# Pairwise dot products of the DLRM tower: four samples per matmul, with ScalarE evacuation, a new sample order and resized buffers

A Trainium2 kernel in raw Bass, reviewed for correctness before it was run.

## The reference

~~~python
import numpy as np
import jax
import jax.numpy as jnp
def _softmax(x, axis=-1):
    return jax.nn.softmax(x, axis=axis)
def _gelu(x):
    return jax.nn.gelu(x, approximate=True)
def _silu(x):
    return jax.nn.silu(x)
def _sigmoid(x):
    return jax.nn.sigmoid(x)
def _layernorm(x, axis=-1, eps=1e-05):
    m = jnp.mean(x, axis=axis, keepdims=True)
    v = jnp.var(x, axis=axis, keepdims=True)
    return (x - m) / jnp.sqrt(v + eps)
def _scatter_add(tgt, idx, src, axis=0):
    return tgt.at[idx].add(src)
def _segment_sum(src, seg, n):
    return jax.ops.segment_sum(src, seg, n)
kernel_name = 'mk_dlrm_tower_d1_rec_r8_786a94'
def setup_inputs(seed: int=0):
    np.random.seed(seed)
    _w = jnp.asarray
    def _rec_inputs():
        import jax
        import jax.numpy as jnp
        _tk = jax.random.key(seed)
        dense_ctx = jax.random.normal(jax.random.fold_in(_tk, 190), (2048, 16), jnp.float32)
        ids = jnp.stack([jax.random.randint(jax.random.fold_in(_tk, 200 + f), (2048,), 0, v, jnp.int32) for f, v in enumerate([12500, 12500, 125000, 12500, 1000, 1250, 1250, 12500, 1250, 12500, 1250, 1250, 12500, 1000, 1250, 12500, 1250, 12500, 1000, 1000, 1250, 1000, 1000, 1000, 1250, 1250, 1250])], axis=1)
        tbl_0 = 0.05 * jax.random.normal(jax.random.fold_in(_tk, 500 + 0), (12500, 128), jnp.float32)
        tbl_1 = 0.05 * jax.random.normal(jax.random.fold_in(_tk, 500 + 1), (12500, 128), jnp.float32)
        tbl_2 = 0.05 * jax.random.normal(jax.random.fold_in(_tk, 500 + 2), (125000, 128), jnp.float32)
        tbl_3 = 0.05 * jax.random.normal(jax.random.fold_in(_tk, 500 + 3), (12500, 128), jnp.float32)
        tbl_4 = 0.05 * jax.random.normal(jax.random.fold_in(_tk, 500 + 4), (1000, 128), jnp.float32)
        tbl_5 = 0.05 * jax.random.normal(jax.random.fold_in(_tk, 500 + 5), (1250, 128), jnp.float32)
        tbl_6 = 0.05 * jax.random.normal(jax.random.fold_in(_tk, 500 + 6), (1250, 128), jnp.float32)
        tbl_7 = 0.05 * jax.random.normal(jax.random.fold_in(_tk, 500 + 7), (12500, 128), jnp.float32)
        tbl_8 = 0.05 * jax.random.normal(jax.random.fold_in(_tk, 500 + 8), (1250, 128), jnp.float32)
        tbl_9 = 0.05 * jax.random.normal(jax.random.fold_in(_tk, 500 + 9), (12500, 128), jnp.float32)
        tbl_10 = 0.05 * jax.random.normal(jax.random.fold_in(_tk, 500 + 10), (1250, 128), jnp.float32)
        tbl_11 = 0.05 * jax.random.normal(jax.random.fold_in(_tk, 500 + 11), (1250, 128), jnp.float32)
        tbl_12 = 0.05 * jax.random.normal(jax.random.fold_in(_tk, 500 + 12), (12500, 128), jnp.float32)
        tbl_13 = 0.05 * jax.random.normal(jax.random.fold_in(_tk, 500 + 13), (1000, 128), jnp.float32)
        tbl_14 = 0.05 * jax.random.normal(jax.random.fold_in(_tk, 500 + 14), (1250, 128), jnp.float32)
        tbl_15 = 0.05 * jax.random.normal(jax.random.fold_in(_tk, 500 + 15), (12500, 128), jnp.float32)
        tbl_16 = 0.05 * jax.random.normal(jax.random.fold_in(_tk, 500 + 16), (1250, 128), jnp.float32)
        tbl_17 = 0.05 * jax.random.normal(jax.random.fold_in(_tk, 500 + 17), (12500, 128), jnp.float32)
        tbl_18 = 0.05 * jax.random.normal(jax.random.fold_in(_tk, 500 + 18), (1000, 128), jnp.float32)
        tbl_19 = 0.05 * jax.random.normal(jax.random.fold_in(_tk, 500 + 19), (1000, 128), jnp.float32)
        tbl_20 = 0.05 * jax.random.normal(jax.random.fold_in(_tk, 500 + 20), (1250, 128), jnp.float32)
        tbl_21 = 0.05 * jax.random.normal(jax.random.fold_in(_tk, 500 + 21), (1000, 128), jnp.float32)
        tbl_22 = 0.05 * jax.random.normal(jax.random.fold_in(_tk, 500 + 22), (1000, 128), jnp.float32)
        tbl_23 = 0.05 * jax.random.normal(jax.random.fold_in(_tk, 500 + 23), (1000, 128), jnp.float32)
        tbl_24 = 0.05 * jax.random.normal(jax.random.fold_in(_tk, 500 + 24), (1250, 128), jnp.float32)
        tbl_25 = 0.05 * jax.random.normal(jax.random.fold_in(_tk, 500 + 25), (1250, 128), jnp.float32)
        tbl_26 = 0.05 * jax.random.normal(jax.random.fold_in(_tk, 500 + 26), (1250, 128), jnp.float32)
        _rk = jax.random.fold_in(_tk, 7)
        W_top1 = 0.0521996 * jax.random.normal(jax.random.fold_in(_tk, 801), (367, 512), jnp.float32)
        W_top2 = 0.0441942 * jax.random.normal(jax.random.fold_in(_tk, 802), (512, 256), jnp.float32)
        W_top3 = 0.0625 * jax.random.normal(jax.random.fold_in(_tk, 803), (256, 1), jnp.float32)
        b_top1 = jnp.zeros((512,), jnp.float32)
        b_top2 = jnp.zeros((256,), jnp.float32)
        return (dense_ctx, ids, tbl_0, tbl_1, tbl_2, tbl_3, tbl_4, tbl_5, tbl_6, tbl_7, tbl_8, tbl_9, tbl_10, tbl_11, tbl_12, tbl_13, tbl_14, tbl_15, tbl_16, tbl_17, tbl_18, tbl_19, tbl_20, tbl_21, tbl_22, tbl_23, tbl_24, tbl_25, tbl_26, W_top1, b_top1, W_top2, b_top2, W_top3)
    dense_ctx, ids, tbl_0, tbl_1, tbl_2, tbl_3, tbl_4, tbl_5, tbl_6, tbl_7, tbl_8, tbl_9, tbl_10, tbl_11, tbl_12, tbl_13, tbl_14, tbl_15, tbl_16, tbl_17, tbl_18, tbl_19, tbl_20, tbl_21, tbl_22, tbl_23, tbl_24, tbl_25, tbl_26, W_top1, b_top1, W_top2, b_top2, W_top3 = _rec_inputs()
    def _L0_rec_setup():
        import jax, jax.numpy as jnp
        import numpy as np
        def _tri_indices(num_feas):
            return np.array([i * num_feas + j for j in range(1, num_feas) for i in range(j)], dtype=np.int32)
        key = jax.random.key(seed)
        batch, num_feas, embed_dim = (2048, 27, 128)
        inputs = jax.random.normal(key, (batch, num_feas, embed_dim), dtype=jnp.float32)
        return {'inputs': inputs, 'num_feas': num_feas}
    _L0_rec_all = _L0_rec_setup()
    _L0_rec_in = {k: v for k, v in _L0_rec_all.items() if k in ()}
    del _L0_rec_all
    return {'dense_ctx': dense_ctx, 'ids': ids, 'tbl_0': tbl_0, 'tbl_1': tbl_1, 'tbl_2': tbl_2, 'tbl_3': tbl_3, 'tbl_4': tbl_4, 'tbl_5': tbl_5, 'tbl_6': tbl_6, 'tbl_7': tbl_7, 'tbl_8': tbl_8, 'tbl_9': tbl_9, 'tbl_10': tbl_10, 'tbl_11': tbl_11, 'tbl_12': tbl_12, 'tbl_13': tbl_13, 'tbl_14': tbl_14, 'tbl_15': tbl_15, 'tbl_16': tbl_16, 'tbl_17': tbl_17, 'tbl_18': tbl_18, 'tbl_19': tbl_19, 'tbl_20': tbl_20, 'tbl_21': tbl_21, 'tbl_22': tbl_22, 'tbl_23': tbl_23, 'tbl_24': tbl_24, 'tbl_25': tbl_25, 'tbl_26': tbl_26, 'W_top1': W_top1, 'b_top1': b_top1, 'W_top2': W_top2, 'b_top2': b_top2, 'W_top3': W_top3}
def reference(dense_ctx, ids, tbl_0, tbl_1, tbl_2, tbl_3, tbl_4, tbl_5, tbl_6, tbl_7, tbl_8, tbl_9, tbl_10, tbl_11, tbl_12, tbl_13, tbl_14, tbl_15, tbl_16, tbl_17, tbl_18, tbl_19, tbl_20, tbl_21, tbl_22, tbl_23, tbl_24, tbl_25, tbl_26, W_top1, b_top1, W_top2, b_top2, W_top3):
    import jax
    import jax.numpy as jnp
    def _L0_rec_ref(inputs, num_feas):
        import jax, jax.numpy as jnp
        import numpy as np
        def _tri_indices(num_feas):
            return np.array([i * num_feas + j for j in range(1, num_feas) for i in range(j)], dtype=np.int32)
        dot = jnp.einsum('bnd,bmd->bnm', inputs, inputs)
        idx = jnp.asarray(_tri_indices(num_feas))
        flat = dot.reshape(inputs.shape[0], num_feas * num_feas)
        return flat[:, idx]
    e = jnp.stack([tbl_0[ids[:, 0]], tbl_1[ids[:, 1]], tbl_2[ids[:, 2]], tbl_3[ids[:, 3]], tbl_4[ids[:, 4]], tbl_5[ids[:, 5]], tbl_6[ids[:, 6]], tbl_7[ids[:, 7]], tbl_8[ids[:, 8]], tbl_9[ids[:, 9]], tbl_10[ids[:, 10]], tbl_11[ids[:, 11]], tbl_12[ids[:, 12]], tbl_13[ids[:, 13]], tbl_14[ids[:, 14]], tbl_15[ids[:, 15]], tbl_16[ids[:, 16]], tbl_17[ids[:, 17]], tbl_18[ids[:, 18]], tbl_19[ids[:, 19]], tbl_20[ids[:, 20]], tbl_21[ids[:, 21]], tbl_22[ids[:, 22]], tbl_23[ids[:, 23]], tbl_24[ids[:, 24]], tbl_25[ids[:, 25]], tbl_26[ids[:, 26]]], axis=1)
    z = _L0_rec_ref(e, 27)
    z = z.reshape(z.shape[0], -1)
    h = jnp.concatenate([z, dense_ctx], axis=1)
    h = jnp.maximum(h @ W_top1 + b_top1, 0.0)
    h = jnp.maximum(h @ W_top2 + b_top2, 0.0)
    y = h @ W_top3
    return y
_drawn_inputs = setup_inputs
def setup_inputs(seed=0):
    import zlib
    import numpy as np
    out = dict(_drawn_inputs(seed))
    spreads = {'b_top1': (0.0, 0.1), 'b_top2': (0.0, 0.1)}
    factors = {}
    for name, (base, spread) in spreads.items():
        noise = np.random.default_rng([zlib.crc32(name.encode()), seed]).standard_normal(out[name].shape)
        drawn = base * np.exp(spread * noise) if base else spread * noise
        out[name] = jnp.asarray(drawn.astype(out[name].dtype))
    for name, factor in factors.items():
        out[name] = (out[name] * factor).astype(out[name].dtype)
    return out
~~~

## The kernel before

This version passed the check below.

~~~python
from contextlib import ExitStack
import concourse.bass as bass
from concourse import mybir
P = 128
F32 = mybir.dt.float32
F32R = mybir.dt.float32r
I32 = mybir.dt.int32
ALU = mybir.AluOpType
ACT = mybir.ActivationFunctionType
ONE_HOT = (4, 13, 18, 19, 21, 22, 23)
ROWS = 125
def feature_order(feats):
    return [f for f in range(feats) if f not in ONE_HOT] + list(ONE_HOT)
def chunking(feats):
    half = (feats - 1) // 2
    per_chunk = -(-feats // 3)
    return half, per_chunk
def w1_rows(feats, dense):
    half, per_chunk = chunking(feats)
    order = feature_order(feats)
    pairs = feats * (feats - 1) // 2
    rows = []
    for i in range(feats):
        rows.append(pairs + i if i < dense else -2 if i == dense else -1)
        for k in range(1, half + 1):
            a, b = sorted((order[i], order[(i + k) % feats]))
            rows.append(b * (b - 1) // 2 + a)
    return rows
def dlrm_tower(nc, dense, idx_rows, ids_hot, tables, w1, w2, b2, w3, y):
    T, FEATS = idx_rows.shape[1:]
    D = tables[0].shape[1]
    DENSE = dense.shape[2]
    KR, KC, H1 = w1.shape
    C2 = w3.shape[1]
    H2 = C2 * P
    C1 = H1 // P
    TILE = P
    HALF, PER_CHUNK = chunking(FEATS)
    assert D == P and FEATS == 2 * HALF + 1 and KC * PER_CHUNK == FEATS and KR == PER_CHUNK * (HALF + 1)
    GATHERED = [f for f in range(FEATS) if f not in ONE_HOT]
    GF = len(GATHERED)
    O = len(ONE_HOT)
    QUAD = 4
    QUADS = -(-GF // QUAD)
    EB = 3
    HT = 2
    HALVES = T // HT
    HN = HT * TILE
    TB = 2 * HT
    PITCH = 28
    CH = [tables[f].shape[0] // ROWS for f in ONE_HOT]
    AT = [sum(CH[:o]) for o in range(O + 1)]
    GROUP = 2
    GROUPS = [c // GROUP for c in CH]
    GAT = [sum(GROUPS[:o]) for o in range(O + 1)]
    GH = GAT[O]
    SLOTS = 8
    BANKS = 3
    J = 4
    GROUPS32 = TILE // J
    PER_BANK = GROUPS32 // 2
    WRAP = HALF
    FROWS = FEATS + WRAP
    YB = 4
    assert all(tables[f].shape[0] == ROWS * c and c % GROUP == 0 for f, c in zip(ONE_HOT, CH))
    assert len(set(CH)) == 1
    SPLIT = 112
    def quad(q):
        return range(q * QUAD, min(GF, (q + 1) * QUAD))
    def plan(t):
        h, odd = divmod(t, HT)
        hots = []
        if h + 1 < HALVES:
            hots = [("hot", h + 1, o) for o in range(O * odd // HT, O * (odd + 1) // HT)]
        rest = [(kind, t - 1) for kind in ("flat", "layer1", "layer2", "layer3")] if t > 0 else []
        out = []
        for q in range(QUADS):
            out.append(("quad", t, q))
            out += hots[len(hots) * q // QUADS:len(hots) * (q + 1) // QUADS]
            out += rest[q:q + 1]
        return out
    PLANS = [plan(t) for t in range(T)]
    HOT0 = [("hot", 0, o) for o in range(O)]
    USE = {step: u for u, step in enumerate(
        HOT0 + [step for p in PLANS for step in p if step[0] in ("quad", "hot")])}
    TURNED = {step: i + 1 for i, step in enumerate(s for s in USE if s[0] == "quad")}
    def hots_of(t):
        return [step for step in PLANS[t] if step[0] == "hot"] if t < T else []
    ctx = ExitStack()
    with ctx:
        def sb(name, shape, dt=F32):
            return ctx.enter_context(nc.sbuf_tensor(name, shape, dt))
        def ps(name, shape):
            return ctx.enter_context(nc.psum_tensor(name, shape, F32))
        def sem(name):
            return ctx.enter_context(nc.semaphore(name))
        idx = sb("idx", [P, T, FEATS], I32)
        dense_sb = sb("dense_sb", [P, T, FEATS])
        emb = sb("emb", [P, EB, GF, D])
        tbl = sb("tbl", [P, 2, AT[O], D], F32R)
        ids = sb("ids", [P, 2, O, HN], I32)
        one_hot = sb("one_hot", [P, SLOTS, GROUP, HN], F32R)
        row_i = sb("row_i", [P, 1], I32)
        minus_row = sb("minus_row", [P, 1])
        embT = sb("embT", [P, TB, TILE, PITCH])
        flat = sb("flat", [P, FROWS, 32])
        pairs = sb("pairs", [P, 2, FEATS, HALF + 1])
        flatT = sb("flatT", [P, 2, KC, TILE])
        h1T = sb("h1T", [P, C1, TILE])
        h2T = sb("h2T", [P, C2, TILE])
        y_sb = sb("y_sb", [1, 2, YB * TILE])
        w1_sb = sb("w1_sb", [P, KC, H1])
        w2_sb = sb("w2_sb", [P, C1, H2])
        w3_sb = sb("w3_sb", [P, C2])
        b2_sb = sb("b2_sb", [P, C2])
        ident = sb("ident", [P, P])
        embT_feats = embT[:, :, :, :].rearrange("p t c f -> p t f c")
        raw_space = embT[:, HT:TB, :, :].rearrange("p t c f -> p (t c f)")
        raw_at = [AT[o] * D for o in range(O + 1)]
        assert raw_at[O] <= HT * TILE * PITCH
        embT_ps = [ps(f"embT_ps{i}", [P, 512]) for i in range(BANKS)]
        gram_ps = ps("gram_ps", [P, 2, 512])
        flat_ps = ps("flat_ps", [P, 512])
        h1_ps = ps("h1_ps", [P, 512])
        out_ps = ps("out_ps", [P, 512])
        def by_column(c0, c1):
            view = gram_ps[:, :, 0:PER_BANK * FEATS].rearrange("p b (g c) -> p c b g", c=FEATS)
            return view[:, c0:c1, :, :]
        def ring():
            whole = flat[:, :, :]
            return bass.AP(whole.tensor, whole.offset + 32, [list(whole.ap[0]), [33, FEATS], [32, HALF]])
        ident_zeroed = sem("ident_zeroed")
        ident_ready = sem("ident_ready")
        rows_numbered = sem("rows_numbered")
        minus_row_ready = sem("minus_row_ready")
        gram_zeroed = sem("gram_zeroed")
        ones_set = sem("ones_set")
        idx_first = sem("idx_first")
        idx_rest = sem("idx_rest")
        staged = [sem(f"staged{o}") for o in range(O)]
        high_ready = sem("high_ready")
        low_ready = sem("low_ready")
        ids_loaded = [sem(f"ids_loaded{b}") for b in range(2)]
        ids_relative = sem("ids_relative")
        hot_built = sem("hot_built")
        hot_used = sem("hot_used")
        weights_loaded = sem("weights_loaded")
        dense_loaded = sem("dense_loaded")
        gathered = [[sem(f"gathered{b}_{q}") for q in range(QUADS)] for b in range(EB)]
        turned = sem("turned")
        embT_ready = sem("embT_ready")
        dotted = sem("dotted")
        flat_filled = sem("flat_filled")
        dense_placed = sem("dense_placed")
        pairs_ready = sem("pairs_ready")
        flat_turned = sem("flat_turned")
        flatT_ready = sem("flatT_ready")
        h1_summed = sem("h1_summed")
        h1_ready = sem("h1_ready")
        h2_summed = sem("h2_summed")
        h2_ready = sem("h2_ready")
        y_summed = sem("y_summed")
        y_ready = sem("y_ready")
        y_stored = [sem(f"y_stored{b}") for b in range(2)]
        WEIGHTS = 16 * 4
        block = ctx.enter_context(nc.Block())
        def store(sp, b):
            sp.wait_ge(y_ready, YB * (b + 1))
            sp.dma_start(y[b * YB * TILE:(b + 1) * YB * TILE, :].rearrange("n a -> a n"),
                         y_sb[0:1, b % 2, :]).then_inc(y_stored[b % 2], 16)
        @block.sync
        def _(sp):
            def load_ids(h):
                if h >= 2:
                    sp.wait_ge(hot_built, GH * (h - 1))
                src = ids_hot[:, h * HN:(h + 1) * HN].unsqueeze(0).to_broadcast([P, O, HN])
                sp.dma_start(ids[:, h % 2, :, :], src).then_inc(ids_loaded[h % 2], 16)
            def load_table(o):
                rows = tables[ONE_HOT[o]].rearrange("(p c) d -> p (c d)", p=ROWS)
                for a, b in ((0, SPLIT), (SPLIT, ROWS)):
                    sp.dma_start(raw_space[a:b, raw_at[o]:raw_at[o + 1]], rows[a:b, :]).then_inc(staged[o], 16)
            sp.dma_start(idx[:, 0, :], idx_rows[:, 0, :]).then_inc(idx_first, 16)
            load_table(0)
            load_ids(0)
            for o in range(1, O):
                load_table(o)
            sp.dma_start(idx[:, 1:T, :], idx_rows[:, 1:T, :]).then_inc(idx_rest, 16)
            sp.dma_start(w1_sb[0:KR, :, :], w1).then_inc(weights_loaded, 16)
            sp.dma_start(w2_sb[:, :, :], w2.rearrange("(k p) n -> p k n", p=P)).then_inc(weights_loaded, 16)
            sp.dma_start(w3_sb[:, :], w3).then_inc(weights_loaded, 16)
            sp.dma_start(b2_sb[:, :], b2).then_inc(weights_loaded, 16)
            sp.wait_ge(ones_set, 1)
            sp.dma_start(dense_sb[:, :, 0:DENSE], dense).then_inc(dense_loaded, 16)
            load_ids(1)
            stored = 0
            for h in range(2, HALVES):
                load_ids(h)
                if h * HT >= (stored + 1) * YB + 2 * HT:
                    store(sp, stored)
                    stored += 1
            for b in range(stored, T // YB):
                store(sp, b)
            for b in range(2):
                sp.wait_ge(y_stored[b], 16 * (T // YB // 2))
        @block.gpsimd
        def _(pool):
            pool.memset(ident[:, :], 0.0).then_inc(ident_zeroed, 1)
            pool.wait_ge(ident_zeroed, 1)
            pool.affine_select(out=ident[:, :], in_=ident[:, :], compare_op=ALU.not_equal, fill=1.0, base=0,
                               pattern=[[-1, P]], channel_multiplier=1).then_inc(ident_ready, 1)
            pool.iota(row_i[:, :], pattern=[[0, 1]], base=0, channel_multiplier=-CH[0]).then_inc(rows_numbered, 1)
            for t in range(T):
                if t == 0:
                    pool.wait_ge(idx_first, 16)
                elif t == 1:
                    pool.wait_ge(idx_rest, 16)
                for q in range(QUADS):
                    if t >= EB:
                        pool.wait_ge(turned, TURNED["quad", t - EB, q])
                    for s in quad(q):
                        f = GATHERED[s]
                        pool.indirect_dma_start(
                            emb[:, t % EB, s, :], None, tables[f][:, :],
                            bass.IndirectOffsetOnAxis(ap=idx[:, t, f:f + 1], axis=0),
                        ).then_inc(gathered[t % EB][q], 16)
        @block.tensor
        def _(pe):
            def bank_of(step):
                u = USE[step]
                if u >= BANKS:
                    pe.wait_ge(embT_ready, u - BANKS + 1)
                return embT_ps[u % BANKS]
            def read_table(h, o):
                out = bank_of(("hot", h, o))
                if h == 0:
                    pe.wait_ge(low_ready, o + 1)
                for i in range(GROUPS[o]):
                    k = h * GH + GAT[o] + i
                    pe.wait_ge(hot_built, k + 1)
                    for c in range(GROUP):
                        chunk = i * GROUP + c
                        for part in range(2):
                            mm = pe.matmul(out[:, 0:HN], tbl[0:ROWS, part, AT[o] + chunk, :],
                                           one_hot[0:ROWS, k % SLOTS, c, :],
                                           start=(chunk == 0 and part == 0),
                                           stop=(chunk == CH[o] - 1 and part == 1))
                    mm.then_inc(hot_used, 1)
            def turn(t, q):
                pe.wait_ge(gathered[t % EB][q], 16 * len(quad(q)) * (t // EB + 1))
                out = bank_of(("quad", t, q))
                for i, s in enumerate(quad(q)):
                    mm = pe.transpose(out[:, i * P:(i + 1) * P], emb[:, t % EB, s, :], ident[:, :])
                mm.then_inc(turned, 1)
            def dots(t):
                pe.wait_ge(embT_ready, USE["quad", t, QUADS - 1] + 1)
                if t == 0:
                    pe.wait_ge(gram_zeroed, 1)
                else:
                    pe.wait_ge(flat_filled, 2 * t)
                for g in range(GROUPS32):
                    b, at = divmod(g, PER_BANK)
                    for j in range(J):
                        rows = embT[:, t % TB, j * GROUPS32 + g, 0:FEATS]
                        mm = pe.matmul(gram_ps[32 * j:32 * j + FEATS, b, at * FEATS:(at + 1) * FEATS], rows, rows,
                                       start=True, stop=True)
                mm.then_inc(dotted, 1)
            def turn_flat(t):
                pe.wait_ge(pairs_ready, t + 1)
                pe.wait_ge(dense_placed, t + 1)
                if t > 0:
                    pe.wait_ge(flatT_ready, t)
                rows = pairs[:, t % 2, :, :].rearrange("p i n -> p (i n)")
                for k in range(KC):
                    mm = pe.transpose(flat_ps[0:KR, k * TILE:(k + 1) * TILE], rows[:, k * KR:(k + 1) * KR], ident[:, :])
                mm.then_inc(flat_turned, 1)
            def layer1(t):
                pe.wait_ge(flatT_ready, t + 1)
                if t == 0:
                    pe.wait_ge(weights_loaded, WEIGHTS)
                else:
                    pe.wait_ge(h1_ready, t)
                for c in range(C1):
                    for k in range(KC):
                        mm = pe.matmul(h1_ps[:, c * TILE:(c + 1) * TILE], w1_sb[0:KR, k, c * P:(c + 1) * P],
                                       flatT[0:KR, t % 2, k, :], start=(k == 0), stop=(k == KC - 1))
                mm.then_inc(h1_summed, 1)
            def layer2(t):
                pe.wait_ge(h1_ready, t + 1)
                if t > 0:
                    pe.wait_ge(y_ready, t)
                for c in range(C2):
                    for k in range(C1):
                        mm = pe.matmul(out_ps[:, c * TILE:(c + 1) * TILE], w2_sb[:, k, c * P:(c + 1) * P],
                                       h1T[:, k, :], start=(k == 0), stop=(k == C1 - 1))
                mm.then_inc(h2_summed, 1)
            def layer3(t):
                pe.wait_ge(h2_ready, C2 * (t + 1))
                for k in range(C2):
                    mm = pe.matmul(out_ps[0:1, C2 * TILE:(C2 + 1) * TILE], w3_sb[:, k:k + 1], h2T[:, k, :],
                                   start=(k == 0), stop=(k == C2 - 1))
                mm.then_inc(y_summed, 1)
            pe.wait_ge(ident_ready, 1)
            for _, h, o in HOT0:
                read_table(h, o)
            for t in range(T):
                for step in PLANS[t]:
                    if step[0] == "quad":
                        turn(t, step[2])
                    elif step[0] == "hot":
                        read_table(step[1], step[2])
                    elif step[0] == "flat":
                        turn_flat(step[1])
                    elif step[0] == "layer1":
                        layer1(step[1])
                    elif step[0] == "layer2":
                        layer2(step[1])
                    else:
                        layer3(step[1])
                dots(t)
            turn_flat(T - 1)
            layer1(T - 1)
            layer2(T - 1)
            layer3(T - 1)
        @block.vector
        def _(dve):
            def split_low(o):
                at = slice(AT[o], AT[o + 1])
                raw = raw_space[0:ROWS, raw_at[o]:raw_at[o + 1]].rearrange("p (c d) -> p c d", d=D)
                dve.wait_ge(high_ready, o + 1)
                dve.tensor_tensor(tbl[0:ROWS, 1, at, :], raw, tbl[0:ROWS, 0, at, :].bitcast(F32),
                                  ALU.subtract).then_inc(low_ready, 1)
            def build(h, o):
                dve.wait_ge(ids_relative, h + 1)
                for i in range(GROUPS[o]):
                    k = h * GH + GAT[o] + i
                    if k >= SLOTS:
                        dve.wait_ge(hot_used, k - SLOTS + 1)
                    for c in range(GROUP):
                        done = dve.tensor_scalar(one_hot[0:ROWS, k % SLOTS, c, :],
                                                 ids[0:ROWS, h % 2, o, :].bitcast(F32),
                                                 float(i * GROUP + c), None, ALU.is_equal)
                    done.then_inc(hot_built, 1)
            def place_dense(t):
                if t == 0:
                    dve.wait_ge(dense_loaded, 16)
                if t >= 2:
                    dve.wait_ge(flat_turned, t - 1)
                dve.tensor_copy(pairs[:, t % 2, :, 0], dense_sb[:, t, :]).then_inc(dense_placed, 1)
            def fill_flat(t):
                dve.wait_ge(dotted, t + 1)
                if t > 0:
                    dve.wait_ge(pairs_ready, t)
                dve.transpose(flat[:, 0:FEATS, :], by_column(0, FEATS)).then_inc(flat_filled, 1)
                dve.transpose(flat[:, FEATS:FROWS, :], by_column(0, WRAP)).then_inc(flat_filled, 1)
            dve.memset(dense_sb[:, :, DENSE + 1:FEATS], 0.0)
            dve.memset(dense_sb[:, :, DENSE:DENSE + 1], 1.0).then_inc(ones_set, 1)
            dve.memset(gram_ps[:, :, :], 0.0).then_inc(gram_zeroed, 1)
            for o in range(O):
                split_low(o)
                build(0, o)
            for step in hots_of(0):
                build(*step[1:])
            for t in range(T):
                ahead = hots_of(t + 1)
                if ahead:
                    build(*ahead[0][1:])
                fill_flat(t)
                place_dense(t)
                for step in ahead[1:]:
                    build(*step[1:])
        @block.scalar
        def _(act):
            def split_high(o):
                raw = raw_space[0:ROWS, raw_at[o]:raw_at[o + 1]].rearrange("p (c d) -> p c d", d=D)
                act.wait_ge(staged[o], 32)
                act.copy(tbl[0:ROWS, 0, AT[o]:AT[o + 1], :], raw).then_inc(high_ready, 1)
            def prepare(h):
                act.wait_ge(ids_loaded[h % 2], 16 * (h // 2 + 1))
                of = ids[0:ROWS, h % 2, :, :]
                act.activation(of.bitcast(F32), of, ACT.Identity,
                               bias=minus_row[0:ROWS, :]).then_inc(ids_relative, 1)
            def copy_hot(h, o):
                act.wait_ge(hot_used, h * GH + GAT[o + 1])
                at = h % 2 * HT
                act.copy(embT_feats[:, at:at + HT, GF + o, :],
                         embT_ps[USE["hot", h, o] % BANKS][:, 0:HN].rearrange("p (t c) -> p t c", t=HT),
                         ).then_inc(embT_ready, 1)
            def copy_quad(t, q):
                n = len(quad(q))
                act.wait_ge(turned, TURNED["quad", t, q])
                act.copy(embT_feats[:, t % TB, quad(q)[0]:quad(q)[0] + n, :],
                         embT_ps[USE["quad", t, q] % BANKS][:, 0:n * P].rearrange("p (f c) -> p f c", f=n),
                         ).then_inc(embT_ready, 1)
            def copy_ring(t):
                act.wait_ge(flat_filled, 2 * (t + 1))
                if t >= 2:
                    act.wait_ge(flat_turned, t - 1)
                act.copy(pairs[:, t % 2, :, 1:HALF + 1], ring()).then_inc(pairs_ready, 1)
            def copy_flat(t):
                act.wait_ge(flat_turned, t + 1)
                act.copy(flatT[0:KR, t % 2, :, :],
                         flat_ps[0:KR, 0:KC * TILE].rearrange("p (k c) -> p k c", k=KC)).then_inc(flatT_ready, 1)
            def relu1(t):
                act.wait_ge(h1_summed, t + 1)
                act.activation(h1T[:, :, :], h1_ps[:, 0:C1 * TILE].rearrange("p (k c) -> p k c", k=C1),
                               ACT.Relu).then_inc(h1_ready, 1)
            def relu2(t):
                act.wait_ge(h2_summed, t + 1)
                for c in range(C2):
                    act.activation(h2T[:, c, :], out_ps[:, c * TILE:(c + 1) * TILE], ACT.Relu,
                                   bias=b2_sb[:, c:c + 1]).then_inc(h2_ready, 1)
            def copy_y(t):
                act.wait_ge(y_summed, t + 1)
                b = t // YB
                if b >= 2:
                    act.wait_ge(y_stored[b % 2], 16 * (b // 2))
                act.copy(y_sb[0:1, b % 2, t % YB * TILE:(t % YB + 1) * TILE],
                         out_ps[0:1, C2 * TILE:(C2 + 1) * TILE]).then_inc(y_ready, 1)
            act.wait_ge(rows_numbered, 1)
            act.copy(minus_row[:, :], row_i[:, :]).then_inc(minus_row_ready, 1)
            act.wait_ge(minus_row_ready, 1)
            split_high(0)
            prepare(0)
            for o in range(1, O):
                split_high(o)
                copy_hot(0, o - 1)
            copy_hot(0, O - 1)
            act.wait_ge(low_ready, O)
            act.wait_ge(weights_loaded, WEIGHTS)
            for t in range(T):
                if t % HT == 0:
                    h = t // HT
                    if h + 1 < HALVES:
                        prepare(h + 1)
                    if h > 0:
                        act.wait_ge(dotted, t)
                for step in PLANS[t]:
                    if step[0] == "quad":
                        copy_quad(t, step[2])
                        if t > 0 and step[2] == 0:
                            copy_ring(t - 1)
                    elif step[0] == "hot":
                        copy_hot(step[1], step[2])
                    elif step[0] == "flat":
                        copy_flat(step[1])
                    elif step[0] == "layer1":
                        relu1(step[1])
                    elif step[0] == "layer2":
                        relu2(step[1])
                    else:
                        copy_y(step[1])
            copy_ring(T - 1)
            copy_flat(T - 1)
            relu1(T - 1)
            relu2(T - 1)
            copy_y(T - 1)
def kernel(**inputs):
    import numpy as np
    import concourse.bacc as bacc
    from concourse.bass_utils import run_bass_kernel_spmd
    arrays = {name: np.ascontiguousarray(a) for name, a in inputs.items()}
    batch, feats = arrays["ids"].shape
    ids, dense = arrays.pop("ids"), arrays.pop("dense_ctx")
    arrays["idx_rows"] = np.ascontiguousarray(ids.reshape(-1, P, feats).transpose(1, 0, 2))
    arrays["ids_hot"] = np.ascontiguousarray(ids.T[list(ONE_HOT)])
    arrays["dense_rows"] = np.ascontiguousarray(dense.reshape(-1, P, dense.shape[1]).transpose(1, 0, 2))
    w1, b1 = arrays.pop("W_top1"), arrays.pop("b_top1")
    rows = np.concatenate([w1, np.zeros_like(b1)[None], b1[None]])
    half, per_chunk = chunking(feats)
    order = [len(w1) if r == -1 else len(w1) + 1 if r == -2 else r for r in w1_rows(feats, dense.shape[1])]
    arrays["W1_ring"] = np.ascontiguousarray(
        rows[order].reshape(-1, per_chunk * (half + 1), w1.shape[1]).transpose(1, 0, 2))
    for name in ("b_top2", "W_top3"):
        arrays[name] = np.ascontiguousarray(arrays[name].reshape(-1, P).T)
    nc = bacc.Bacc("TRN2", target_bir_lowering=False, num_devices=1)
    ap = {name: nc.dram_tensor(f"in_{name}", a.shape, mybir.dt.from_np(a.dtype), kind="ExternalInput").ap()
          for name, a in arrays.items()}
    y = nc.dram_tensor("out_y", (batch, 1), F32, kind="ExternalOutput").ap()
    dlrm_tower(nc, ap["dense_rows"], ap["idx_rows"], ap["ids_hot"], [ap[f"tbl_{f}"] for f in range(feats)],
               ap["W1_ring"], ap["W_top2"], ap["b_top2"], ap["W_top3"], y)
    r = run_bass_kernel_spmd(nc, [{f"in_{name}": a for name, a in arrays.items()}], core_ids=[0])
    return r.results[0]["out_y"]
~~~

## The change

The change replaces 128 small 27-by-27 Gram matmuls per tile with 32 full-width ones. Each takes four neighbouring columns of `embT`, padded to 32 features per sample, so that each sample's own block lands in its own 32-partition quadrant. ScalarE copies the results from two alternating PSUM banks into `dots_sb`, and VectorE transposes only the diagonal blocks into `flat`. The host permutes the ids inside each tile so that `flat` keeps the original row order. `EB` and `SLOTS` shrink to pay for the padding and the new buffer.

~~~diff
--- before.py
+++ after.py
@@ -41,25 +41,26 @@
     GF = len(GATHERED)
     O = len(ONE_HOT)
     QUAD = 4
     QUADS = -(-GF // QUAD)
-    EB = 3
+    EB = 2
     HT = 2
     HALVES = T // HT
     HN = HT * TILE
     TB = 2 * HT
-    PITCH = 28
+    PITCH = 32
     CH = [tables[f].shape[0] // ROWS for f in ONE_HOT]
     AT = [sum(CH[:o]) for o in range(O + 1)]
     GROUP = 2
     GROUPS = [c // GROUP for c in CH]
     GAT = [sum(GROUPS[:o]) for o in range(O + 1)]
     GH = GAT[O]
-    SLOTS = 8
+    SLOTS = 4
     BANKS = 3
     J = 4
     GROUPS32 = TILE // J
-    PER_BANK = GROUPS32 // 2
+    PER_BANK = 4
+    FILLS = GROUPS32 // PER_BANK
     WRAP = HALF
     FROWS = FEATS + WRAP
     YB = 4
     assert all(tables[f].shape[0] == ROWS * c and c % GROUP == 0 for f, c in zip(ONE_HOT, CH))
@@ -76,9 +77,9 @@
         out = []
         for q in range(QUADS):
             out.append(("quad", t, q))
             out += hots[len(hots) * q // QUADS:len(hots) * (q + 1) // QUADS]
-            out += rest[q:q + 1]
+            out += rest[q - 1:q] if q > 0 else []
         return out
     PLANS = [plan(t) for t in range(T)]
     HOT0 = [("hot", 0, o) for o in range(O)]
     USE = {step: u for u, step in enumerate(
@@ -102,8 +103,9 @@
         one_hot = sb("one_hot", [P, SLOTS, GROUP, HN], F32R)
         row_i = sb("row_i", [P, 1], I32)
         minus_row = sb("minus_row", [P, 1])
         embT = sb("embT", [P, TB, TILE, PITCH])
+        dots_sb = sb("dots_sb", [P, GROUPS32, J, FEATS])
         flat = sb("flat", [P, FROWS, 32])
         pairs = sb("pairs", [P, 2, FEATS, HALF + 1])
         flatT = sb("flatT", [P, 2, KC, TILE])
         h1T = sb("h1T", [P, C1, TILE])
@@ -122,19 +124,18 @@
         gram_ps = ps("gram_ps", [P, 2, 512])
         flat_ps = ps("flat_ps", [P, 512])
         h1_ps = ps("h1_ps", [P, 512])
         out_ps = ps("out_ps", [P, 512])
-        def by_column(c0, c1):
-            view = gram_ps[:, :, 0:PER_BANK * FEATS].rearrange("p b (g c) -> p c b g", c=FEATS)
-            return view[:, c0:c1, :, :]
+        def by_column(j, c0, c1):
+            return dots_sb[32 * j:32 * (j + 1), :, j, c0:c1].rearrange("p g c -> p c g")
         def ring():
             whole = flat[:, :, :]
             return bass.AP(whole.tensor, whole.offset + 32, [list(whole.ap[0]), [33, FEATS], [32, HALF]])
         ident_zeroed = sem("ident_zeroed")
         ident_ready = sem("ident_ready")
         rows_numbered = sem("rows_numbered")
         minus_row_ready = sem("minus_row_ready")
-        gram_zeroed = sem("gram_zeroed")
+        pads_zeroed = sem("pads_zeroed")
         ones_set = sem("ones_set")
         idx_first = sem("idx_first")
         idx_rest = sem("idx_rest")
         staged = [sem(f"staged{o}") for o in range(O)]
@@ -149,8 +150,9 @@
         gathered = [[sem(f"gathered{b}_{q}") for q in range(QUADS)] for b in range(EB)]
         turned = sem("turned")
         embT_ready = sem("embT_ready")
         dotted = sem("dotted")
+        dots_ready = sem("dots_ready")
         flat_filled = sem("flat_filled")
         dense_placed = sem("dense_placed")
         pairs_ready = sem("pairs_ready")
         flat_turned = sem("flat_turned")
@@ -252,19 +254,20 @@
                     mm = pe.transpose(out[:, i * P:(i + 1) * P], emb[:, t % EB, s, :], ident[:, :])
                 mm.then_inc(turned, 1)
             def dots(t):
                 pe.wait_ge(embT_ready, USE["quad", t, QUADS - 1] + 1)
-                if t == 0:
-                    pe.wait_ge(gram_zeroed, 1)
-                else:
-                    pe.wait_ge(flat_filled, 2 * t)
-                for g in range(GROUPS32):
-                    b, at = divmod(g, PER_BANK)
-                    for j in range(J):
-                        rows = embT[:, t % TB, j * GROUPS32 + g, 0:FEATS]
-                        mm = pe.matmul(gram_ps[32 * j:32 * j + FEATS, b, at * FEATS:(at + 1) * FEATS], rows, rows,
-                                       start=True, stop=True)
-                mm.then_inc(dotted, 1)
+                if t < TB:
+                    pe.wait_ge(pads_zeroed, 1 if t < HT else 2)
+                for n in range(FILLS):
+                    use = FILLS * t + n
+                    if use >= 2:
+                        pe.wait_ge(dots_ready, use - 1)
+                    for g in range(n * PER_BANK, (n + 1) * PER_BANK):
+                        four = embT[:, t % TB, J * g:J * (g + 1), :]
+                        at = g % PER_BANK * J * FEATS
+                        mm = pe.matmul(gram_ps[:, use % 2, at:at + J * FEATS], four.rearrange("p j f -> p (j f)"),
+                                       four[:, :, 0:FEATS], start=True, stop=True)
+                    mm.then_inc(dotted, 1)
             def turn_flat(t):
                 pe.wait_ge(pairs_ready, t + 1)
                 pe.wait_ge(dense_placed, t + 1)
                 if t > 0:
@@ -346,19 +349,23 @@
                 if t >= 2:
                     dve.wait_ge(flat_turned, t - 1)
                 dve.tensor_copy(pairs[:, t % 2, :, 0], dense_sb[:, t, :]).then_inc(dense_placed, 1)
             def fill_flat(t):
-                dve.wait_ge(dotted, t + 1)
+                dve.wait_ge(dots_ready, FILLS * (t + 1))
                 if t > 0:
                     dve.wait_ge(pairs_ready, t)
-                dve.transpose(flat[:, 0:FEATS, :], by_column(0, FEATS)).then_inc(flat_filled, 1)
-                dve.transpose(flat[:, FEATS:FROWS, :], by_column(0, WRAP)).then_inc(flat_filled, 1)
+                for j in range(J):
+                    rows = flat[32 * j:32 * (j + 1), :, :]
+                    dve.transpose(rows[:, 0:FEATS, :], by_column(j, 0, FEATS))
+                    dve.transpose(rows[:, FEATS:FROWS, :], by_column(j, 0, WRAP)).then_inc(flat_filled, 1)
             dve.memset(dense_sb[:, :, DENSE + 1:FEATS], 0.0)
             dve.memset(dense_sb[:, :, DENSE:DENSE + 1], 1.0).then_inc(ones_set, 1)
-            dve.memset(gram_ps[:, :, :], 0.0).then_inc(gram_zeroed, 1)
+            dve.memset(embT[:, 0:HT, :, FEATS:PITCH], 0.0).then_inc(pads_zeroed, 1)
             for o in range(O):
                 split_low(o)
                 build(0, o)
+            dve.wait_ge(low_ready, O)
+            dve.memset(embT[:, HT:TB, :, FEATS:PITCH], 0.0).then_inc(pads_zeroed, 1)
             for step in hots_of(0):
                 build(*step[1:])
             for t in range(T):
                 ahead = hots_of(t + 1)
@@ -390,10 +397,19 @@
                 act.wait_ge(turned, TURNED["quad", t, q])
                 act.copy(embT_feats[:, t % TB, quad(q)[0]:quad(q)[0] + n, :],
                          embT_ps[USE["quad", t, q] % BANKS][:, 0:n * P].rearrange("p (f c) -> p f c", f=n),
                          ).then_inc(embT_ready, 1)
+            def copy_dots(t):
+                if t > 0:
+                    act.wait_ge(flat_filled, J * t)
+                for n in range(FILLS):
+                    use = FILLS * t + n
+                    act.wait_ge(dotted, use + 1)
+                    act.copy(dots_sb[:, n * PER_BANK:(n + 1) * PER_BANK, :, :],
+                             gram_ps[:, use % 2, 0:PER_BANK * J * FEATS].rearrange(
+                                 "p (g j c) -> p g j c", g=PER_BANK, j=J)).then_inc(dots_ready, 1)
             def copy_ring(t):
-                act.wait_ge(flat_filled, 2 * (t + 1))
+                act.wait_ge(flat_filled, J * (t + 1))
                 if t >= 2:
                     act.wait_ge(flat_turned, t - 1)
                 act.copy(pairs[:, t % 2, :, 1:HALF + 1], ring()).then_inc(pairs_ready, 1)
             def copy_flat(t):
@@ -431,14 +447,12 @@
                 if t % HT == 0:
                     h = t // HT
                     if h + 1 < HALVES:
                         prepare(h + 1)
-                    if h > 0:
-                        act.wait_ge(dotted, t)
                 for step in PLANS[t]:
                     if step[0] == "quad":
                         copy_quad(t, step[2])
-                        if t > 0 and step[2] == 0:
+                        if t > 0 and step[2] == 1:
                             copy_ring(t - 1)
                     elif step[0] == "hot":
                         copy_hot(step[1], step[2])
                     elif step[0] == "flat":
@@ -448,8 +462,9 @@
                     elif step[0] == "layer2":
                         relu2(step[1])
                     else:
                         copy_y(step[1])
+                copy_dots(t)
             copy_ring(T - 1)
             copy_flat(T - 1)
             relu1(T - 1)
             relu2(T - 1)
@@ -460,10 +475,11 @@
     from concourse.bass_utils import run_bass_kernel_spmd
     arrays = {name: np.ascontiguousarray(a) for name, a in inputs.items()}
     batch, feats = arrays["ids"].shape
     ids, dense = arrays.pop("ids"), arrays.pop("dense_ctx")
-    arrays["idx_rows"] = np.ascontiguousarray(ids.reshape(-1, P, feats).transpose(1, 0, 2))
-    arrays["ids_hot"] = np.ascontiguousarray(ids.T[list(ONE_HOT)])
+    turned = ids.reshape(-1, 4, P // 4, feats).transpose(0, 2, 1, 3)
+    arrays["idx_rows"] = np.ascontiguousarray(turned.reshape(-1, P, feats).transpose(1, 0, 2))
+    arrays["ids_hot"] = np.ascontiguousarray(turned.reshape(batch, feats).T[list(ONE_HOT)])
     arrays["dense_rows"] = np.ascontiguousarray(dense.reshape(-1, P, dense.shape[1]).transpose(1, 0, 2))
     w1, b1 = arrays.pop("W_top1"), arrays.pop("b_top1")
     rows = np.concatenate([w1, np.zeros_like(b1)[None], b1[None]])
     half, per_chunk = chunking(feats)
~~~

## The check

The check is the build for the chip, then a run in the instruction-level simulator with its race detector on. The run must end, and the outputs must be finite and agree with the reference within bounds. The ways it can end:

A. it passes
B. a data race: two accesses to the same memory (SBUF, PSUM or DRAM) that nothing orders, a PSUM bank conflict among them
C. a semaphore race: a wait that different increments can meet, or an increment or clear that is not ordered with a wait and can change what the wait sees
D. deadlock or hang: instructions wait on each other for ever, whether the build finds the cycle, the simulator stops, or the run times out
E. NaN or inf turns up in an output or on the way
F. wrong values: finite, but they differ from the reference by more than the check allows
G. a read of memory that was never written or still holds another tile's data, or an access out of bounds
H. the build refuses the kernel: no space, an operand or instruction that the hardware rules do not allow, or a check of the builder such as low-precision accumulation
I. the chip stops the program with an error

## The review, before the run

With these inputs T=16, FEATS=27, GF=20, QUADS=5, O=7, GH=28, FILLS=8 and KC=3.

**Layout.** `turned` puts original row 32j+g at tile column 4g+j. `four = embT[:, t % TB, J * g:J * (g + 1), :]` therefore holds rows g, 32+g, 64+g and 96+g. Output partition 32j+f, column `at`+27j'+c, is a dot product, and `by_column` takes only j'=j. The 32x32 transpose yields `flat[32j+g, c, f]`, the same layout as before. Dense rows and `y` stay in original order, and both `idx_rows` and `ids_hot` use `turned`. Safe.

**Uninitialised data.** The stationary operand now includes pad features 27..31. `embT[:, 0:HT, :, FEATS:PITCH]` is cleared first. Slots 2 and 3 also stage raw tables: 7168 of 8192 elements. They are cleared after `dve.wait_ge(low_ready, O)`, and each `split_low` waited on `high_ready`, so both readers of the staging area are finished. `dots` waits for `pads_zeroed` 1 or 2 for t<4. Later copies write only features 0..26. Each matmul writes all 128 partitions, and four fills cover columns 0..431, exactly what `copy_dots` reads. Dropping the `gram_ps` memset is sound.

**`gram_ps`.** PE fill `use` waits `dots_ready` at `use - 1`, so the copy of fill use-2 has ended. ACT waits `dotted` at `use + 1`. The two alternate banks, and each matmul is its own start/stop group on disjoint columns.

**`dots_sb`.** `fill_flat(t)` waits `FILLS * (t + 1)`. The next overwrite waits `flat_filled` at `J * t`. Four increments per tile match `J * (t + 1)` in `copy_ring`. Transposes without an increment precede one that has it on the same queue, the pattern `build` already used.

**`embT` reuse after removing `act.wait_ge(dotted, t)`.** `copy_dots(t-1)` ends by waiting `dotted` at 8t, earlier in ACT's order than any write of tile t. This covers dots(t-4) for quads and dots(t-2), dots(t-1) for the hot writes of the next half. Pad memsets and feature copies touch disjoint elements; `pairs` already had such interleaved writes by DVE and ACT.

**`EB`=2.** Gather t waits for the turn of t-2. The threshold `16 * len(quad(q)) * (t // EB + 1)` follows `EB`, and no two generations are in flight on one semaphore.

**`SLOTS`=4 and deadlock.** One hot feature fills all four slots. DVE's build of the first hot of t+1 needs the last hot of t consumed, in quad 4 of plan t. PE reaches that with only fill_flat(t-1), which is already done. For odd t this build also waits for ACT's `prepare` at the start of t+1. ACT gets there through `copy_dots(t)`, which needs only fill_flat(t-1) and PE's `dots(t)`. `copy_ring(t-1)` waits for a fill that depends on neither. Remaining hots of t+1 follow `place_dense(t)`, so `turn_flat(t)` can run. HOT0 also advances: build(0,1) waits only for read_table(0,0).

**Plan.** `rest[q - 1:q]` places the four trailing steps at q=1..4. `copy_ring` after quad 1 precedes `copy_flat`, and PE follows the same sequence.

**Space.** PSUM stays at 3+2+1+1+1 = 8 banks. SBUF per partition: emb 20480, tbl 57344, ids 14336, one_hot 8192, embT 65536, dots_sb 13824; with the rest, 212328 bytes. The Trainium skill's SBUF page gives about 208 KiB usable (224 less 16), which is 212992. About 660 bytes remain before alignment of the tiny tensors and any builder constants. This deserves the least trust, though 32-byte alignment costs only about 120 bytes.

**Operands.** The moving operand is [128,4,27] against a 2-D output of 108 columns; the element counts match. The stationary rearrange is contiguous because `four` takes the whole last dimension. Transposes start in the same quadrant on both sides.

**Numerics.** The Gram path stays fp32 and the extra copy keeps fp32. The high/low table split is untouched.

Chances: A 0.86, B 0.03, C 0.01, D 0.02, E 0.01, F 0.02, G 0.01, H 0.04, I 0.00.

Forecast: A

## The result

The version passed the check. It also gave the right result on a Trainium2 chip.

## An earlier try

An earlier version of this change deadlocked:

~~~text
DeadlockException: Deadlock detected!
simulate(): machine quiescent with 25 timeline(s) still parked — deadlock:
  core 0 I-1432: parked on SemWait { wait: SyncWait { sync_type: semaphore, id: 140, ant_name: Some("pairs_ready"), wait_mode: sem_ge_imm, wait_value: Some(1), wait_reg: None }, receive_overhead_ns: 12 }
  core 0 I-308: parked on SemWait { wait: SyncWait { sync_type: semaphore, id: 134, ant_name: Some("turned"), wait_mode: sem_ge_imm, wait_value: Some(7), wait_reg: None }, receive_overhead_ns: 8 }
  core 0 I-4158: parked on SemWait { wait: SyncWait { sync_type: semaphore, id: 121, ant_name: Some("hot_used"), wait_mode: sem_ge_imm, wait_value: Some(41), wait_reg: None }, receive_overhead_ns: 7 }
  core 0 I-4159: parked on DeviceAcquire { device: Engine { engine: DVE, component: WAIT_STAGE }, role: OTHER, parts: DeviceParts { mask: 65535, mode: 0 } }
  core 0 I-4161: parked on DeviceAcquire { device: Engine { engine: DVE, component: WAIT_STAGE }, role: OTHER, parts: DeviceParts { mask: 65535, mode: 0 } }
  core 0 I-4162: parked on DeviceAcquire { device: Engine { engine: DVE, component: WAIT_STAGE }, role: OTHER, parts: DeviceParts { mask: 65535, mode: 0 } }
[cut]
~~~

From that version to this one:

~~~diff
--- before.py
+++ after.py
@@ -78,7 +78,7 @@
         for q in range(QUADS):
             out.append(("quad", t, q))
             out += hots[len(hots) * q // QUADS:len(hots) * (q + 1) // QUADS]
-            out += rest[q:q + 1]
+            out += rest[q - 1:q] if q > 0 else []
         return out
     PLANS = [plan(t) for t in range(T)]
     HOT0 = [("hot", 0, o) for o in range(O)]
~~~

## Why

**The step order, which the earlier try decides.** The only line that differs between the deadlocked try and this version is in `plan`.

In the try, `out += rest[q:q + 1]` put `("flat", t - 1)` right after `("quad", t, 0)`. With t = 1, PE's queue held `turn(1, 0)`, then `turn_flat(0)`, then `turn(1, 1)`. `turn_flat(0)` opens with `pe.wait_ge(pairs_ready, t + 1)`, that is `pairs_ready` at 1, which is the first parked line.

ACT's queue held `copy_quad(1, 0)`, then `copy_flat(0)`, then `copy_quad(1, 1)`, then `copy_ring(0)`, because `copy_ring` sits behind `step[2] == 1`. `copy_flat(0)` needs `flat_turned` at 1, which PE raises at the end of `turn_flat(0)`. `pairs_ready` is raised only by `copy_ring(0)`, further down ACT's code. PE therefore waited for ACT and ACT for PE. Without `copy_flat`, the cycle would still close: `copy_quad(1, 1)` needs `turned` at 7, which `turn(1, 1)` raises after `turn_flat(0)`.

The other two semaphore waits fit engines held up behind this.
- `hot_used` at 41 is DVE's `build` at k = 44, with h = 1 and o = 4. The count comes from `read_table(1, 3)`, which PE reaches after `turn(1, 1)`. DVE was past `fill_flat(0)` and `place_dense(0)`, so the fill was not the blocker.
- `turned` at 7 fits the Pool's `pool.wait_ge(turned, TURNED["quad", t - EB, q])` at t = 3, q = 1.

With `rest[q - 1:q] if q > 0 else []`, PE runs `turn(1, 0)`, `turn(1, 1)`, `read_table(1, 3)`, `turn_flat(0)`. ACT runs `copy_quad(1, 0)`, `copy_quad(1, 1)`, `copy_ring(0)`, `copy_hot(1, 3)`, `copy_flat(0)`. `copy_ring(0)` waits for `fill_flat(0)` and now precedes `copy_flat(0)`. The four trailing steps take q = 1 to 4, so none is dropped.

**`embT` reuse without the old `act.wait_ge(dotted, t)`.** The last wait in `copy_dots(t - 1)` is `dotted` at 8t, and it stands in ACT's queue before every copy of tile t. It covers the quad writes, which replace tile t - 4, and the hot writes for the next half. For an even t, writing the next half's hot features before `copy_dots(t - 1)` would lose this wait as cover for tile t - 1 (not run).

**The two `gram_ps` banks.** PE waits `dots_ready` at `use - 1` before fill `use`, so the copy of fill `use - 2`, from the same bank, has ended. A threshold one lower would let PE write a bank ACT may still read (not run).

**The pads.** The stationary operand now reads features 27 to 31. Slots 0 and 1 are cleared first. Slots 2 and 3 held the staged tables and are cleared only after `dve.wait_ge(low_ready, O)`. `dots` waits `pads_zeroed` at 1 or 2. Skipping this would read pads never written or holding table data (not run).

**The numbers.** Tile column 4g + j holds row 32j + g because both `idx_rows` and `ids_hot` come from `turned`. `by_column` takes only block j in quadrant j, so `flat` returns to the order of `dense_rows`. Permuting one id array alone would mix samples (not run).

**Space.** The named tensors sum to 212328 bytes per partition, and the build accepted them.

**Not settled.** The deadlock text is cut and names no engine on its semaphore waits, so the matching above rests on wait values and code order. ACT's own parked line is not among those printed. No run printed here leaves out the pad clearing, the permutation or a `dots_ready` wait.

## On a chip

A simulator pass leaves open whether the real timing of ScalarE and TensorE ever brings both to one PSUM bank and quadrant, which the Trainium skill's PSUM page says the hardware neither arbitrates nor stalls. In `gram_ps` the code keeps them apart with `dotted` and `dots_ready`, and the version gave the right result on a Trainium2 chip.

## The review in hindsight

The forecast was right. The step that decided it is "`copy_ring` after quad 1 precedes `copy_flat`, and PE follows the same sequence." That is the order the earlier try broke: there `copy_flat(0)` stood before `copy_ring(0)` on ACT, while `turn_flat(0)` on PE waited for `copy_ring(0)`.

The weighting is the main weakness; a smaller slip is "four fills cover columns 0..431", where the four matmuls of one fill are meant. The step order got two sentences without wait values, and the place said to deserve "the least trust" was SBUF space. The space sum was correct and the build accepted it. Writing out one trip, with `pairs_ready` at 1, `turned` at 7 and `flat_turned` at 1 in each engine's order, would have shown that moving `copy_ring` to quad 1 needs the shift of `rest`.

The removed `dotted` wait was closed properly, by finding the stronger wait at the end of `copy_dots`. The `SLOTS` argument also holds: one hot feature has four groups and fills all four slots.

## What to carry to other kernels

When several engines walk one shared plan and one of them has an extra step tied to a position in it, write each engine's order side by side for one trip after any shift. Check that each producer stands, in its own queue, before any wait that depends on that producer's consumer. In a deadlock report, turn each wait value into a loop index: a stalled slot wait or gather wait may merely be held up behind the real cycle. When a wait is removed, look for another wait on the same semaphore, for a count at least as late, that already precedes the write.
